# A change to a kernel

A Trainium2 kernel in raw Bass. Each change is traced through the code before it is run; then its result is given, and at the end why.

## The inputs

From the reference program:

~~~python
kernel_name = 'mk_vit_tower_d4_tok_img768_r4_85742b'
~~~

The reference program's inputs, by name, type and shape:

~~~text
x: float32 [64, 64, 64, 3]
L0_tok_W: float32 [768, 192]
L0_tok_b: float32 [192]
L0_tok_pos_emb: float32 [16, 192]
L0_attn_delay_weights: int32 [1, 192]
L0_attn_membrane_potentials: float32 [1, 192]
L0_attn_decay_constant: float32 []
L0_attn_Wq: float32 [192, 192]
L0_attn_Wk: float32 [192, 192]
L0_attn_Wv: float32 [192, 192]
L0_attn_Wo: float32 [192, 192]
L0_attn_bo: float32 [192]
L0_ffn_router_w: float32 [8, 192]
L0_ffn_router_b: float32 [8]
L0_ffn_expert_w: float32 [8, 192, 192]
L0_ffn_expert_b: float32 [8, 192]
L1_attn_Wqkv: float32 [576, 192]
L1_attn_Wproj: float32 [192, 192]
L1_attn_bproj: float32 [192]
L1_attn_s_q: float32 []
L1_attn_s_k: float32 []
L1_attn_s_v: float32 []
L1_attn_s_attn: float32 []
L1_attn_s_after: float32 []
L1_ffn_attn_q: float32 [4, 192, 768]
L1_ffn_attn_k: float32 [4, 192, 768]
L1_ffn_attn_v: float32 [4, 192, 768]
L1_ffn_attn_o: float32 [4, 768, 192]
L1_ffn_ffn_wi: float32 [4, 192, 768]
L1_ffn_ffn_wo: float32 [4, 768, 192]
L1_ffn_ln1: float32 [4, 192]
L1_ffn_ln2: float32 [4, 192]
L1_ffn_ln_f: float32 [192]
L1_ffn_rel_emb: float32 [32, 12]
L1_ffn_gate_w: float32 [2, 192, 8]
L1_ffn_moe_w1: float32 [2, 8, 192, 768]
L1_ffn_moe_w2: float32 [2, 8, 768, 192]
L2_attn_Wq: float32 [192, 192]
L2_attn_bq: float32 [192]
L2_attn_Wk: float32 [192, 192]
L2_attn_bk: float32 [192]
L2_attn_Wv: float32 [192, 192]
L2_attn_bv: float32 [192]
L2_attn_Wo: float32 [192, 192]
L2_attn_bo: float32 [192]
L2_ffn_Wr: float32 [16, 192]
L2_ffn_W1: float32 [16, 192, 768]
L2_ffn_b1: float32 [16, 768]
L2_ffn_W2: float32 [16, 768, 192]
L2_ffn_b2: float32 [16, 192]
L3_attn_wq: float32 [192, 192]
L3_attn_bq: float32 [192]
L3_attn_wk: float32 [192, 192]
L3_attn_bk: float32 [192]
L3_attn_wv: float32 [192, 192]
L3_attn_bv: float32 [192]
L3_attn_wo: float32 [192, 192]
L3_attn_bo: float32 [192]
L3_ffn_router_w: float32 [16, 192]
L3_ffn_w1: float32 [192, 3072]
L3_ffn_w2: float32 [3072, 192]
~~~

## The kernel

This version passes the check below. Parts that the changes do not touch are left out, as marked.

~~~python
from contextlib import ExitStack
import concourse.bass as bass
from concourse import mybir
import numpy as np
ALU = mybir.AluOpType
ACT = mybir.ActivationFunctionType
# ... lines 7 to 12 stand in the diff
TOK = BATCH * SEQ
NT = TOK // P
CH = 96
HALF = 512
PATCH_CHUNKS = 8
FF = 768
FC = FF // P
HEADS = 12
HPU = 3
# ... lines 22 to 27 stand in the diff
def allocate(nc, ctx):
    k = Kern()
    k.nc = nc
    def sb(name, shape, dt=F32):
        return ctx.enter_context(nc.sbuf_tensor(name, shape, dt))
    def sem(name):
        return ctx.enter_context(nc.semaphore(name))
    k.bank = [ctx.enter_context(nc.psum_tensor(f"bank{i}", [P, HALF], F32)) for i in range(8)]
    k.h = sb("h", [P, NT, DIM])
    k.z = sb("z", [P, NT, DIM])
    k.xn = sb("xn", [P, NT, DIM])
# ... lines 39 to 44 left out
    k.lnw = sb("lnw", [CH, 2])
    k.ident = sb("ident", [P, P])
# ... lines 47 to 50 left out
    k.headmask = sb("headmask", [CH, 2, 6])
    k.rope = sb("rope", [CH, 4, SEQ])
    k.before = [sb(f"before{n}", [P, n_e, n_e]) for n, n_e in enumerate((8, 16, 16))]
    k.scal = sb("scal", [P, 8])
    k.feat = sb("feat", [CH, 9, 2])
    k.bias = sb("bias", [P, DIM])
    k.logits = sb("logits", [P, NT, 16])
    k.ex = sb("ex", [P, NT, 16])
    k.cw = sb("cw", [P, NT, 16])
    k.cwT = sb("cwT", [16, TOK])
    k.bout = sb("bout", [16, DIM])
    k.rb = sb("rb", [P, 16])
    k.wr = sb("wr", [CH, 2, 16])
    k.red = sb("red", [P, 4, NT])
# ... lines 65 to 70 stand in the diff
    k.wA = sb("wA", [P, 6 * FF])
# ... lines 72 to 78 stand in the diff
        k.sems.append(s)
# ... lines 80 to 86 stand in the diff
    assert len(k.sem_range) == len(nums)
    return k
def end_phase(k):
    k.nc.all_engine_barrier(sems_to_clear=k.sem_range)
def issue_loads(sp, k, loads):
    for dst, src in loads:
        sp.dma_start(dst, src).then_inc(k.loaded, 16)
    if loads:
        sp.wait_ge(k.loaded, 16 * len(loads))
def chain(eng, sem):
    count = [0]
    def link(ins, n=1):
        count[0] += 1
        ins.then_inc(sem, 1)
        eng.wait_ge(sem, count[0])
    return link
def load_phase(k, loads):
    with k.nc.Block(no_gpsimd_drain=True) as block:
        @block.sync
# ... lines 106 to 112 stand in the diff
            for j in range(HPU):
# ... lines 114 to 119 stand in the diff
    with nc.Block(no_gpsimd_drain=True) as block:
        @block.sync
        def _(sp):
            issue_loads(sp, k, loads)
        @block.tensor
        def _(pe):
            for t in range(NT):
                for c in range(PATCH_CHUNKS):
                    mm = pe.matmul(k.bank[t][:, 0:DIM], patches[:, c, t * P:(t + 1) * P], w[:, c, :],
                                   start=(c == 0), stop=(c == PATCH_CHUNKS - 1))
                mm.then_inc(k.turned, 1)
        @block.vector
        def _(dve):
            link = chain(dve, k.dve_step)
            link(dve.tensor_tensor(pos[:], pos[:], k.bias[:], ALU.add))
            for t in range(NT):
                dve.wait_ge(k.turned, t + 1)
                dve.tensor_tensor(k.h[:, t, :], k.bank[t][:, 0:DIM], pos[:], ALU.add)
    end_phase(k)
def norm_stats(k, dve, link, src, eps, rms):
# ... lines 140 to 146 left out
    if rms:
        link(dve.tensor_tensor(k.var[:], mean, mean, ALU.mult))
        link(dve.tensor_tensor(k.var[:], k.var[:], var, ALU.add))
        dve.tensor_scalar(k.var[:], k.var[:], eps, None, ALU.add).then_inc(k.std_in, 1)
    else:
        dve.tensor_scalar(k.var[:], var, eps, None, ALU.add).then_inc(k.std_in, 1)
    dve.wait_ge(k.std_out, 1)
    link(dve.reciprocal(k.rstd[:], k.std[:]))
def norm_phase(k, src, eps, rms=False, dst=None, loads=()):
# ... lines 156 to 161 left out
    with nc.Block(no_gpsimd_drain=True) as block:
        @block.sync
        def _(sp):
            issue_loads(sp, k, loads)
        @block.scalar
        def _(act):
            act.wait_ge(k.std_in, 1)
            act.activation(k.std[:], k.var[:], ACT.Sqrt).then_inc(k.std_out, 1)
            for n in range(2):
                act.wait_ge(k.turned, 4 * (n + 1))
                if rms:
                    act.activation(out_T(0, n), bank_of(0, n), ACT.Copy, scale=k.lnw[:, 0:1])
                else:
                    act.activation(out_T(0, n), bank_of(0, n), ACT.Copy)
        @block.vector
        def _(dve):
            link = chain(dve, k.dve_step)
            norm_stats(k, dve, link, src, eps, rms)
            for t in range(NT):
                if rms:
                    ins = dve.tensor_scalar(k.xn[:, t, :], src[:, t, :], k.rstd[:, t:t + 1], None, ALU.mult)
                else:
                    ins = dve.tensor_scalar(k.xn[:, t, :], src[:, t, :], k.mv[:, t, 0:1], k.rstd[:, t:t + 1],
                                            ALU.subtract, ALU.mult)
                ins.then_inc(k.normed, 1)
            for n in range(2):
                dve.wait_ge(k.turned, 4 * (n + 1))
# ... lines 189 to 193 left out
        def _(pe):
            for t in range(NT):
                pe.wait_ge(k.normed, t + 1)
                for c in range(2):
                    mm = pe.transpose(k.bank[2 * (t // 4) + c][0:CH, (t % 4) * P:(t % 4 + 1) * P],
                                      k.xn[:, t, c * CH:(c + 1) * CH], k.ident[:])
                mm.then_inc(k.turned, 1)
    end_phase(k)
def final_norm_phase(k, eps):
    with k.nc.Block(no_gpsimd_drain=True) as block:
        @block.scalar
        def _(act):
            act.wait_ge(k.std_in, 1)
            act.activation(k.std[:], k.var[:], ACT.Sqrt).then_inc(k.std_out, 1)
        @block.vector
        def _(dve):
            link = chain(dve, k.dve_step)
            norm_stats(k, dve, link, k.z, eps, True)
            for t in range(NT):
                last = dve.scalar_tensor_tensor(k.xn[:, t, :], k.z[:, t, :], k.rstd[:, t:t + 1], k.bias[:],
                                                ALU.mult, ALU.mult)
            link(last)
            dve.tensor_tensor(k.h[:], k.h[:], k.xn[:], ALU.add)
    end_phase(k)
def attention_phase(k, units, width, dim, units_per_bank, heads_in, score, masks, value, ctx_out, prep=None,
# ... lines 219 to 228 left out
    with nc.Block(no_gpsimd_drain=True) as block:
        @block.sync
        def _(sp):
            issue_loads(sp, k, loads)
        @block.gpsimd
        def _(pool):
            if prep is not None:
                for u in range(units):
                    if u >= 3:
                        pool.wait_ge(k.scores, u - 2)
                    prep(pool, u, kmask[u % 3]).then_inc(k.masked_k, 1)
# ... lines 240 to 272 left out
        def _(act):
            for u in range(units):
                act.wait_ge(k.max_done, u + 1)
                if u >= P_RING:
                    act.wait_ge(k.p_turned, u - P_RING + 1)
                for j in range(width):
                    ins = act.activation(pbuf[u % P_RING][:, j * P:(j + 1) * P], s_bank(u)[:, j * P:(j + 1) * P],
                                         ACT.Exp, bias=k.nmax[:, u, j:j + 1], accum_out=k.rsum[:, u, j:j + 1])
                ins.then_inc(k.exp_done, 1)
        @block.vector
        def _(dve):
            link = chain(dve, k.dve_step)
            for s in range(units + 4):
# ... lines 286 to 296 left out
                if u >= 0 and u % units_per_bank == units_per_bank - 1:
                    b = u // units_per_bank
                    first = b * units_per_bank
# ... lines 300 to 305 left out
def out_projection_phase(k, tiles, chunks, rows, ctx, w, dst, bias, loads=()):
    nc = k.nc
    per_bank = min(chunks, 3)
    nb = chunks // per_bank
    def turn_bank(i, c):
        return k.bank[(i % 2) * nb + c // per_bank][0:rows, (c % per_bank) * P:(c % per_bank + 1) * P]
    with nc.Block(no_gpsimd_drain=True) as block:
        @block.sync
        def _(sp):
            issue_loads(sp, k, loads)
        @block.gpsimd
        def _(pool):
            if bias is not None:
                for t in tiles:
                    pool.tensor_tensor(dst[:, t, :], dst[:, t, :], bias[:], ALU.add).then_inc(k.pool_step, 1)
# ... lines 321 to 350 left out
        def _(dve):
            for i, t in enumerate(tiles):
                if bias is not None:
                    dve.wait_ge(k.pool_step, i + 1)
                dve.wait_ge(k.pv_done, i + 1)
                dve.tensor_tensor(dst[:, t, :], k.bank[4 + i % 2][:, 0:DIM], dst[:, t, :],
                                  ALU.add).then_inc(k.evacuated_v, 1)
# ... lines 358 to 366 left out
def narrow_heads_attention(k, qT, kT, v, maskb, ctx, loads=()):
# ... lines 368 to 379 left out
def rope_projection_phase(k, w, biases, rope, qT, kT, v, loads=()):
# ... lines 381 to 386 left out
    with nc.Block(no_gpsimd_drain=True) as block:
        @block.sync
        def _(sp):
            issue_loads(sp, k, loads)
# ... lines 391 to 422 left out
        def _(pool):
            for i, (which, m, n) in enumerate(jobs):
                pool.wait_ge(k.evacuated_v, 2 * i + 2)
                pool.tensor_tensor((qT, kT)[which][:, m, n * HALF:(n + 1) * HALF], k.tmp[i % 2][0:CH, 0, :],
                                   k.tmp[i % 2][0:CH, 1, :], ALU.add).then_inc(k.pool_step, 1)
    end_phase(k)
def delay_bits_phase(k, delays, mem):
    with k.nc.Block(no_gpsimd_drain=True) as block:
# ... lines 431 to 446 left out
def delay_phase(k, dT, loads):
    steps = (16, 8, 4, 2, 1)
    widths = (31, 23, 19, 17, 16)
    with k.nc.Block(no_gpsimd_drain=True) as block:
        @block.sync
        def _(sp):
            issue_loads(sp, k, loads)
        @block.scalar
        def _(act):
            for i in range(5):
                for c in range(2):
                    if i:
                        act.wait_ge(k.evacuated_v, 2 * (i - 1) + c + 1)
                    act.activation(k.moved[:, c, :, 0:widths[i]],
                                   k.xe[:, c, :, steps[i]:steps[i] + widths[i]], ACT.Copy,
                                   scale=k.bit[:, i, c:c + 1]).then_inc(k.evacuated_a, 1)
        @block.vector
        def _(dve):
            for i in range(5):
                for c in range(2):
                    dve.wait_ge(k.evacuated_a, 2 * i + c + 1)
                    stay = k.xe[:, c, :, 0:widths[i]]
                    out = stay if i < 4 else dT[:, c, :].rearrange("p (b s) -> p b s", s=SEQ)
                    dve.scalar_tensor_tensor(out, stay, k.nbit[:, i, c:c + 1], k.moved[:, c, :, 0:widths[i]],
                                             ALU.mult, ALU.add).then_inc(k.evacuated_v, 1)
    end_phase(k)
def l0_projection_phase(k, w, dT, qT, kT, v):
    jobs = [(which, m, n) for which in range(2) for m in range(2) for n in range(2)]
    with k.nc.Block(no_gpsimd_drain=True) as block:
        @block.tensor
        def _(pe):
            for i, (which, m, n) in enumerate(jobs):
# ... lines 479 to 481 left out
                mm.then_inc(k.turned, 1)
            for t in range(NT):
# ... lines 484 to 487 left out
                mm.then_inc(k.turned, 1)
        @block.scalar
        def _(act):
            for i, (which, m, n) in enumerate(jobs):
                if i == 4:
                    act.wait_ge(k.half_sum, 1)
                act.wait_ge(k.turned, i + 1)
                src = k.bank[i][0:CH, :]
# ... lines 496 to 498 left out
                else:
                    act.activation(kT[:, m, n * HALF:(n + 1) * HALF], src, ACT.Identity, scale=float(DIM ** -0.5),
                                   bias=k.mp[:, m:m + 1]).then_inc(k.evacuated_a, 1)
        @block.vector
        def _(dve):
# ... lines 504 to 510 left out
            dve.tensor_scalar(k.mp[:], k.mp[:], 0.1, None, ALU.mult).then_inc(k.half_sum, 1)
            for i in range(NT // 2):
                dve.wait_ge(k.turned, len(jobs) + 2 * i + 2)
                dve.tensor_copy(v[:, 2 * i:2 * i + 2, :].rearrange("p t d -> p (t d)"), k.bank[i][:, 0:2 * DIM])
    end_phase(k)
def l0_attention(k, qT, kT, v, ctx):
# ... lines 517 to 521 left out
                               kT[:, c, t * P:(t + 1) * P], start=False, stop=(j == 1 and c == 1))
        return mm
    def ctx_out(b, bank, inv):
        return (bank.rearrange("p (t d) -> p t d", t=2), ctx[:, 2 * b:2 * b + 2, :],
                inv.rearrange("p u j -> p (u j)").unsqueeze(2).broadcast_to([P, 2, DIM]))
# ... lines 527 to 533 stand in the diff
    with nc.Block(no_gpsimd_drain=True) as block:
        @block.sync
        def _(sp):
            issue_loads(sp, k, loads)
        @block.tensor
        def _(pe):
            for t in range(NT):
                for c in range(2):
# ... lines 542 to 547 stand in the diff
                    mm = pe.transpose(k.bank[1 + t // 4][0:n_e, (t % 4) * P:(t % 4 + 1) * P], cw[:, t, :],
                                      k.ident[:])
                mm.then_inc(k.turned, 1)
        @block.scalar
        def _(act):
            act.wait_ge(k.std_in, 1)
            act.activation(ex, ex, ACT.Exp).then_inc(k.std_out, 1)
            if want_T:
                act.wait_ge(k.turned, 2)
                for n in range(2):
                    act.activation(k.cwT[0:n_e, n * HALF:(n + 1) * HALF], k.bank[1 + n][0:n_e, :], ACT.Copy)
        @block.vector
        def _(dve):
            link = chain(dve, k.dve_step)
            dve.wait_ge(k.turned, 1)
# ... lines 563 to 574 left out
            a, b = (x[:].rearrange("p (t e f) -> p t e f", t=NT, f=n_e) for x in
                    (k.rank_a[:, 0:NT * n_e * n_e], k.rank_b[:, 0:NT * n_e * n_e]))
            dve.tensor_tensor(a, other, mine, ALU.is_gt)
            link(dve.tensor_tensor(b, other, mine, ALU.is_equal))
# ... lines 579 to 584 stand in the diff
            if norm != "all":
                link(dve.tensor_reduce(k.red[:, 2, :], cw, AX_X, ALU.add))
            if norm == "probs":
                link(dve.scalar_tensor_tensor(k.red[:, 2, :], k.red[:, 1, :], 1e-9, k.red[:, 2, :],
                                              ALU.mult, ALU.add))
            den = k.red[:, 1, :] if norm == "all" else k.red[:, 2, :]
# ... lines 591 to 596 stand in the diff
    with k.nc.Block(no_gpsimd_drain=True) as block:
        @block.sync
        def _(sp):
            issue_loads(sp, k, loads)
        @block.tensor
        def _(pe):
            i = 0
            for t in range(NT):
                for p in range(pairs + 1):
                    if i >= 8:
                        pe.wait_ge(k.evacuated_v, i - 7)
# ... lines 608 to 614 left out
                    mm.then_inc(k.turned, 1)
                    i += 1
        @block.vector
        def _(dve):
            link = chain(dve, k.dve_step)
            i = 0
            for t in range(NT):
                for p in range(pairs + 1):
                    dve.wait_ge(k.turned, i + 1)
                    if p == 0:
                        link(dve.tensor_tensor(k.h[:, t, :], k.bank[i % 8][:, 0:DIM], k.h[:, t, :], ALU.add))
                    else:
                        for s in range(2):
                            e = 2 * (p - 1) + s
                            link(dve.scalar_tensor_tensor(k.h[:, t, :], k.bank[i % 8][:, s * DIM:(s + 1) * DIM],
                                                          k.cw[:, t, e:e + 1], k.h[:, t, :], ALU.mult, ALU.add))
# ... lines 631 to 655 stand in the diff
    units = 2 * slots
    n_g = len(groups)
    per_bank = min(n_g, 2)
    banks = 4 * (n_g // per_bank)
# ... lines 660 to 662 left out
    def first(pe, r, u):
# ... lines 664 to 666 left out
        for m in range(FC):
            g = (r * units + u) * FC + m
            pe.wait_ge(k.hid_step, g + 1)
# ... lines 670 to 672 left out
            mm.then_inc(k.l1_done, 1)
    def second(pe, r, u):
        s = u // 2
        pe.wait_ge(k.hid_step, 4 + (r * units + u + 1) * FC)
        for t in range(4):
            for b in range(n_g // per_bank):
                i = t * (n_g // per_bank) + b
                pe.wait_ge(k.acc_step, start - 4 * per_bank + ((r * units + u) * banks + i + 1) * per_bank)
# ... lines 681 to 686 left out
                mm.then_inc(k.l2_done, 1)
    with nc.Block(no_gpsimd_drain=True) as block:
        @block.sync
        def _(sp):
            for s in range(slots):
                sp.sem_inc(k.w_loaded[s], 16)
            if rounds > 1:
                with sp.Fori(0, rounds - 1) as r:
                    for s in range(slots):
                        sp.wait_ge(k.acc_step, start + (r * units + 2 * (s + 1)) * unit_steps)
                        w1, w2, b1 = expert(2 * r + 2 + s)
                        sp.dma_start(k.w1[s][:], w1).then_inc(k.w_loaded[s], 16)
                        sp.dma_start(k.w2[s][:], w2).then_inc(k.w_loaded[s], 16)
# ... lines 700 to 705 stand in the diff
                first(pe, r, 0)
                for u in range(units):
                    if u + 1 < units:
                        first(pe, r, u + 1)
# ... lines 710 to 716 left out
        def _(act):
            act.sem_inc(k.hid_step, 4)
            def body(r):
                for u in range(units):
                    act.wait_ge(k.acc_step, (r * units + u + 1) * unit_steps)
                    for m in range(FC):
                        act.wait_ge(k.l1_done, (r * units + u) * FC + m + 1)
                        src = k.bank[(u * FC + m) % 4][:]
                        if use_b1:
                            ins = act.activation(k.hT[u % 2][:, m, :], src, func, bias=k.b1[u // 2][:, m:m + 1])
                        else:
                            ins = act.activation(k.hT[u % 2][:, m, :], src, func)
                        ins.then_inc(k.hid_step, 1)
# ... lines 730 to 735 left out
        def _(dve):
            dve.sem_inc(k.acc_step, start)
            def body(r):
                for u in range(units):
                    for t in range(4):
                        tile = 4 * (u % 2) + t
                        for b in range(n_g // per_bank):
                            i = t * (n_g // per_bank) + b
                            dve.wait_ge(k.l2_done, (r * units + u) * banks + i + 1)
                            for j in range(per_bank):
                                step = ((r * units + u) * banks + i) * per_bank + j
                                dve.wait_ge(k.acc_step, start + step - (3 if n_g == 1 else 0))
                                src = k.bank[4 + (u * banks + i) % 4][:, j * DIM:(j + 1) * DIM]
                                out = dst[:, tile, :]
                                if weighted:
                                    col = (slots * r + u // 2) * n_g + b * per_bank + j
                                    ins = dve.scalar_tensor_tensor(out, src, k.cw[:, tile, bass.ds(col, 1)], out,
                                                                   ALU.mult, ALU.add)
                                else:
                                    ins = dve.tensor_tensor(out, src, out, ALU.add)
                                ins.then_inc(k.acc_step, 1)
# ... lines 757 to 762 left out
def quant_projection_phase(k, w, qi, ki, vi, loads=()):
    jobs = [(which, m, n) for which in range(2) for m in range(2) for n in range(2)]
    total = len(jobs) + NT // 2
    def place(i):
# ... lines 767 to 771 left out
    with k.nc.Block(no_gpsimd_drain=True) as block:
        @block.sync
        def _(sp):
            issue_loads(sp, k, loads)
        @block.tensor
        def _(pe):
            for i in range(total):
                if i >= 8:
                    pe.wait_ge(k.evacuated_v, i - 7)
# ... lines 781 to 794 left out
        def _(dve):
            link = chain(dve, k.dve_step)
            link(dve.reciprocal(k.rscal[:], k.scal[:, 0:6]))
            for i in range(total):
                bank, rows, cols, col, _ = place(i)
# ... lines 800 to 809 left out
        def _(pool):
            for i in range(total):
                _, rows, cols, _, dst = place(i)
                pool.wait_ge(k.quant_a, i + 1)
                pool.tensor_scalar(dst, k.tmp[i % 2][0:rows, 1, 0:cols], -ROUND, None, ALU.add).then_inc(k.pool_step, 1)
    end_phase(k)
def quant_attention_phase(k, qi, ki, vi, ctx, loads=()):
    nc = k.nc
    units = 4 * NT
    with nc.Block(no_gpsimd_drain=True) as block:
        @block.sync
        def _(sp):
            issue_loads(sp, k, loads)
        @block.gpsimd
        def _(pool):
            for u in range(units):
                t, g = u // 4, u % 4
                h0 = HPU * (g % 2)
                if u >= 3:
                    pool.wait_ge(k.scores, u - 2)
                q = qi[:, g // 2, t * P:(t + 1) * P].unsqueeze(1).broadcast_to([CH, HPU, P])
                mask = k.headmask[:, 0, h0:h0 + HPU].unsqueeze(2).broadcast_to([CH, HPU, P])
                pool.tensor_tensor(k.kmaskb[u % 3][:], q, mask, ALU.mult).then_inc(k.masked_k, 1)
# ... lines 833 to 856 left out
        def _(act):
            act.wait_ge(k.half_sum, 1)
            for u in range(units):
                act.wait_ge(k.scores, u + 1)
                if u >= 2:
                    act.wait_ge(k.max_done, u - 1)
                act.activation(k.tmp[u % 2][:, 0, 0:HPU * P], k.bank[u % 4][:, 0:HPU * P], ACT.Copy,
                               scale=k.qscale[:, 0:1]).then_inc(k.exp_done, 1)
        @block.vector
        def _(dve):
# ... lines 867 to 875 left out
            def quantise(u):
                a, b = k.tmp[u % 2][:, 0, 0:HPU * P], k.tmp[u % 2][:, 1, 0:HPU * P]
                dve.wait_ge(k.exp_done, u + 1)
                ins = dve.scalar_tensor_tensor(b, a, k.rscal[:, C_SATTN:C_SATTN + 1], blk, ALU.mult, ALU.mult)
# ... lines 880 to 901 left out
def t5_bias_phase(k, bias16, full):
    with k.nc.Block(no_gpsimd_drain=True) as block:
# ... lines 904 to 917 left out
def t5_projection_phase(k, w, qT, kT, v, loads=()):
    jobs = [(which, m, n) for n in range(2) for which in range(2) for m in range(FC)]
    total = len(jobs) + 2 * NT
    with k.nc.Block(no_gpsimd_drain=True) as block:
        @block.sync
        def _(sp):
            issue_loads(sp, k, loads)
        @block.tensor
        def _(pe):
            for i in range(total):
                if i >= 8:
                    pe.wait_ge(k.evacuated_a if i % 2 == 0 else k.evacuated_v, (i - 8) // 2 + 1)
# ... lines 930 to 939 left out
                mm.then_inc(k.turned, 1)
        def evacuate(eng, parity, copy, done):
            for i in range(parity, total, 2):
                eng.wait_ge(k.turned, i + 1)
                if i < len(jobs):
                    which, m, n = jobs[i]
                    ins = copy((qT, kT)[which][:, m, n * HALF:(n + 1) * HALF], k.bank[i % 8][:])
                else:
                    t = (i - len(jobs)) // 2
                    ins = copy(v[:, t, parity * FF // 2:(parity + 1) * FF // 2], k.bank[i % 8][:, 0:FF // 2])
                ins.then_inc(done, 1)
        @block.scalar
        def _(act):
            evacuate(act, 0, lambda o, i: act.activation(o, i, ACT.Copy), k.evacuated_a)
        @block.vector
        def _(dve):
            evacuate(dve, 1, dve.tensor_copy, k.evacuated_v)
    end_phase(k)
def t5_attention(k, qT, kT, v, loads=()):
# ... lines 959 to 968 left out
    def masks(u):
        _, m0, odd = parts(u)
        first = 2 * m0 + odd
# ... lines 972 to 976 left out
    def ctx_out(b, bank, inv):
        t, m0 = b // 2, 3 * (b % 2)
        dst = qT[:, m0:m0 + 3, t * P:(t + 1) * P].rearrange("p m (o d) -> p o m d", o=2)
        return (bank.rearrange("p (o m d) -> p o m d", o=2, m=3), dst,
                inv.unsqueeze(3).broadcast_to([P, 2, 3, 64]))
    attention_phase(k, 4 * NT, HPU, 64, 2, None, score, masks, value, ctx_out, loads=loads)
# ... lines 983 to 992 stand in the diff
            return [(wA6, a[name][:, 0:5]), (woA, a[name][:, 5]), (k.bias[:], a[bias_name])]
        def expert_slots(w1, w2, b1, base=0):
            loads = []
            for s in range(2):
                loads += [(k.w1[s][:], w1(base + s)), (k.w2[s][:], w2(base + s))]
                if b1 is not None:
                    loads.append((k.b1[s][:], b1(base + s)))
            return loads
        with stage() as st:
            patches = tensor(st, "patches", [CH, PATCH_CHUNKS, TOK])
# ... lines 1003 to 1015 stand in the diff
            with stage() as sub:
                k.xe = tensor(sub, "xe", [CH, 2, BATCH, 3 * SEQ])
                k.moved = tensor(sub, "moved", [CH, 2, BATCH, 31])
                k.shift = tensor(sub, "shift", [CH, 2])
# ... lines 1020 to 1072 left out
        with stage() as st:
# ... lines 1074 to 1082 left out
            with nc.Fori(0, 2) as r:
                for j in range(2):
# ... lines 1085 to 1102 left out
                                             wo5, k.z, None)
                    with stage() as sub:
                        k.hT = [tensor(sub, f"t5_hT{j}{i}", [P, FC, HALF]) for i in range(2)]
                        k.rank_a = tensor(sub, f"t5_ra{j}", [P, NT * 64])
# ... lines 1107 to 1119 stand in the diff
            return store(k, out)
        for level in (2, 3):
            with stage() as st:
                qT = tensor(st, f"l{level}_qT", [CH, 2, TOK])
# ... lines 1124 to 1138 left out
            if stop <= 2 * level + 1:
                return store(k, out)
            with stage() as st:
                with stage() as sub:
# ... lines 1143 to 1162 stand in the diff
                return store(k, out)
def t5_start_phase(k):
    with k.nc.Block(no_gpsimd_drain=True) as block:
        @block.vector
        def _(dve):
            dve.tensor_copy(k.z[:], k.xn[:])
    end_phase(k)
def store(k, out):
    with k.nc.Block(no_gpsimd_drain=True) as block:
        @block.sync
        def _(sp):
            sp.dma_start(out, k.h[:]).then_inc(k.stored, 16)
            sp.wait_ge(k.stored, 16)
# ... lines 1176 to 1183 left out
def rows(v):
    v = np.asarray(v).reshape(1, -1)
    return np.repeat(v, P, axis=0)
def columns(v):
    return np.asarray(v).reshape(2, CH).T
def lay_out(i):
# ... lines 1190 to 1192 left out
    a["patches"] = x.transpose(1, 0, 2)
    a["wtok"] = i["L0_tok_W"].reshape(PATCH_CHUNKS, CH, DIM).transpose(1, 0, 2)
    a["pos"] = np.concatenate([i["L0_tok_pos_emb"]] * (P // SEQ), axis=0)
    a["btok"] = rows(i["L0_tok_b"])
# ... lines 1197 to 1202 stand in the diff
    a["headmask"] = np.stack([head, head * np.float32(0.25)], axis=1)
    pos = np.arange(SEQ, dtype=np.float32)
    inv2 = (1.0 / 10000.0 ** (np.arange(0, 16, 2, dtype=np.float32) / 16)).astype(np.float32)
    ang2 = pos[None, :] * inv2[:, None]
# ... lines 1207 to 1267 left out
    w1, w2 = i["L3_ffn_w1"][:, cols], i["L3_ffn_w2"][cols]
# ... lines 1269 to 1283 left out
~~~

## The check

Each version is built for the chip and then run in the instruction-level simulator with its race detector on. The run must end, and the outputs must be finite and agree with the reference within bounds. A version can fail by a data race, a semaphore race, a deadlock, NaN or inf, wrong values, a read of memory that it has not written, or a refusal by the build. The simulator fills memory that was never written with NaN and refuses most reads of bytes that still belong to an earlier tile.

## Change 1, to the kernel above

~~~diff
--- before.py
+++ after.py
@@ -7,6 +7,7 @@
 F32 = mybir.dt.float32
 BF16 = mybir.dt.bfloat16
 I32 = mybir.dt.int32
+U32 = mybir.dt.uint32
 AX_X = mybir.AxisListType.X
 P = 128
 BATCH, SEQ, DIM = 64, 16, 192
@@ -22,6 +23,10 @@
 BIG = 2.0 ** 100
 ROUND = 1.5 * 2.0 ** 23
 S_RING, PT_RING, O_RING, P_RING = 3, 2, 3, 3
+X_SLOTS, W_SLOTS, O_SLOTS = 3, 3, 3
+def blocks_for(n_e):
+    return (2 * TOK + n_e * (P - 1)) // P
+NB_MAX = blocks_for(16)
 C_DECAY, C_SQ, C_SK, C_SV, C_SATTN, C_SAFTER = range(6)
 class Kern:
     pass
@@ -65,6 +70,19 @@
     k.nmax = sb("nmax", [P, 32, HPU])
     k.rsum = sb("rsum", [P, 32, HPU])
     k.rinv = sb("rinv", [P, 32, HPU])
+    k.tri = sb("tri", [P, P], BF16)
+    k.onesb = sb("onesb", [P, P], BF16)
+    k.iota = sb("iota", [P, NB_MAX])
+    k.sel = sb("sel", [P, 2, NT, 16])
+    k.selb = sb("selb", [P, NT * 16], BF16)
+    k.base = sb("base", [P, NT, 16])
+    k.picked = sb("picked", [P, 2, NT, 16])
+    k.plan = sb("plan", [P, 4, 16])
+    k.place = sb("place", [P, 2, NT])
+    k.place_i = sb("place_i", [P, 2, NT], U32)
+    k.gate = sb("gate", [P, 2, NT])
+    k.owner_f = sb("owner_f", [P, NB_MAX])
+    k.owner = sb("owner", [P, NB_MAX], I32)
     k.w1 = [sb(f"w1_{s}", [CH, 2, FF]) for s in range(2)]
     k.w2 = [sb(f"w2_{s}", [P, FC, DIM]) for s in range(2)]
     k.b1 = [sb(f"b1_{s}", [P, FC]) for s in range(2)]
@@ -72,7 +90,11 @@
     names = ("loaded", "dve_step", "pool_step", "normed", "std_in", "std_out", "turned", "evacuated_a",
              "evacuated_v", "scores", "max_done", "exp_done", "p_turned", "pt_copied", "pv_done", "o_copied",
              "masked_k", "l1_done", "hid_step", "l2_done", "acc_step", "w_free0", "w_free1",
-             "w_loaded0", "w_loaded1", "half_sum", "quant_a", "stored")
+             "w_loaded0", "w_loaded1", "half_sum", "quant_a", "stored", "sent", "owner_known",
+             "rows_turned", "rows_copied", "counted", "chosen")
+    names += tuple(f"x_loaded{i}" for i in range(X_SLOTS))
+    names += tuple(f"w1_loaded{i}" for i in range(W_SLOTS)) + tuple(f"w2_loaded{i}" for i in range(W_SLOTS))
+    names += tuple(f"row_in{t}" for t in range(NT)) + tuple(f"back{o}" for o in range(O_SLOTS))
     k.sems = []
     for n in names:
         s = sem(n)
@@ -80,7 +102,11 @@
     (k.loaded, k.dve_step, k.pool_step, k.normed, k.std_in, k.std_out, k.turned, k.evacuated_a,
      k.evacuated_v, k.scores, k.max_done, k.exp_done, k.p_turned, k.pt_copied, k.pv_done, k.o_copied,
      k.masked_k, k.l1_done, k.hid_step, k.l2_done, k.acc_step, w_free0, w_free1,
-     w_loaded0, w_loaded1, k.half_sum, k.quant_a, k.stored) = k.sems
+     w_loaded0, w_loaded1, k.half_sum, k.quant_a, k.stored, k.sent, k.owner_known,
+     k.rows_turned, k.rows_copied, k.counted, k.chosen, *rest) = k.sems
+    k.x_loaded, rest = rest[:X_SLOTS], rest[X_SLOTS:]
+    k.w1_loaded, k.w2_loaded, rest = rest[:W_SLOTS], rest[W_SLOTS:2 * W_SLOTS], rest[2 * W_SLOTS:]
+    k.row_in, k.back = rest[:NT], rest[NT:]
     k.w_free, k.w_loaded = [w_free0, w_free1], [w_loaded0, w_loaded1]
     nums = [s.num for s in k.sems]
     k.sem_range = range(min(nums), max(nums) + 1)
@@ -106,7 +132,7 @@
         def _(sp):
             issue_loads(sp, k, loads)
     end_phase(k)
-def masks_phase(k, causal01):
+def masks_phase(k, causal01, tri01, zero):
     with k.nc.Block(no_gpsimd_drain=True) as block:
         @block.vector
         def _(dve):
@@ -114,6 +140,15 @@
                 dve.tensor_scalar(k.maskb[:, j, :], k.blk[:, j, :], -1.0, BIG, ALU.add, ALU.mult)
                 dve.tensor_scalar(k.causalb[:, j, :], causal01[:], -1.0, BIG, ALU.add, ALU.mult)
             dve.tensor_copy(k.identb[:], k.ident[:])
+            dve.tensor_copy(k.tri[:], tri01[:])
+            dve.memset(k.onesb[:], 1.0)
+            dve.memset(zero[:], 0.0).then_inc(k.dve_step, 1)
+        @block.sync
+        def _(sp):
+            sp.wait_ge(k.dve_step, 1)
+            sp.dma_start(k.rows_in.rearrange("(b p) d -> p b d", p=P),
+                         zero[:].unsqueeze(1).broadcast_to([P, NB_MAX, DIM])).then_inc(k.stored, 16)
+            sp.wait_ge(k.stored, 16)
     end_phase(k)
 def embed_phase(k, patches, w, pos, loads):
     nc = k.nc
@@ -527,7 +562,7 @@
     attention_phase(k, NT // 2, 2, DIM, 1, None, score,
                     lambda u: [k.maskb[:, 0:2, :].rearrange("p j q -> p (j q)")],
                     lambda u, j: v[:, 2 * u + j, :], ctx_out)
-def router_phase(k, n_e, top, norm, before, has_bias, want_T, loads=()):
+def router_phase(k, n_e, top, norm, before, has_bias, want_T, loads=(), sparse=False):
     nc = k.nc
     lg, ex = k.logits[:, :, 0:n_e], k.ex[:, :, 0:n_e]
     cw = k.cw[:, :, 0:n_e]
@@ -542,6 +577,17 @@
                     mm = pe.matmul(k.bank[0][:, t * n_e:(t + 1) * n_e], k.xT[:, c, t * P:(t + 1) * P],
                                    k.wr[:, c, 0:n_e], start=(c == 0), stop=(c == 1))
             mm.then_inc(k.turned, 1)
+            if sparse:
+                pe.wait_ge(k.chosen, 1)
+                for t in range(NT):
+                    mm = pe.matmul(k.bank[4][:, 0:n_e], k.onesb[:], k.selb[:, t * n_e:(t + 1) * n_e],
+                                   start=(t == 0), stop=(t == NT - 1))
+                mm.then_inc(k.counted, 1)
+                width = NT * n_e
+                for s in range(NT):
+                    mm = pe.matmul(k.bank[3][:, s * n_e:width], (k.onesb if s else k.tri)[:],
+                                   k.selb[:, 0:width - s * n_e], start=(s == 0), stop=(s == NT - 1))
+                mm.then_inc(k.counted, 1)
             if want_T:
                 pe.wait_ge(k.normed, 1)
                 for t in range(NT):
@@ -579,6 +625,12 @@
             link(dve.tensor_tensor(b, b, earlier, ALU.mult))
             link(dve.tensor_tensor(a, a, b, ALU.add))
             link(dve.tensor_reduce(cw, a, AX_X, ALU.add))
+            if sparse:
+                dve.tensor_scalar(k.selb[:, 0:NT * n_e].rearrange("p (t e) -> p t e", e=n_e), cw, float(top), None,
+                                  ALU.is_lt).then_inc(k.chosen, 1)
+                for c in range(2):
+                    link(dve.tensor_scalar(k.sel[:, c, :, 0:n_e], cw, float(c), None, ALU.is_equal))
+                plan_blocks(k, dve, link, n_e, before)
             dve.wait_ge(k.std_out, 1)
             link(dve.tensor_reduce(k.red[:, 1, :], ex, AX_X, ALU.add))
             link(dve.scalar_tensor_tensor(cw, cw, float(top), ex, ALU.is_lt, ALU.mult))
@@ -591,6 +643,186 @@
             link(dve.reciprocal(k.red[:, 3, :], den))
             dve.tensor_tensor(cw, cw, k.red[:, 3, :].unsqueeze(2).broadcast_to([P, NT, n_e]),
                               ALU.mult).then_inc(k.normed, 1)
+            if sparse:
+                dve.wait_ge(k.normed, 1)
+                for c in range(2):
+                    link(dve.tensor_tensor(k.picked[:, c, :, 0:n_e], k.sel[:, c, :, 0:n_e], cw, ALU.mult))
+                    link(dve.tensor_reduce(k.gate[:, c, :], k.picked[:, c, :, 0:n_e], AX_X, ALU.add))
+    end_phase(k)
+def plan_blocks(k, dve, link, n_e, before):
+    nb = blocks_for(n_e)
+    used, first, end = (k.plan[:, i, 0:n_e] for i in range(3))
+    dve.wait_ge(k.counted, 1)
+    link(dve.tensor_scalar(used, k.bank[4][:, 0:n_e], 1.0 / P, (P - 1.0) / (2 * P), ALU.mult, ALU.add))
+    link(dve.tensor_scalar(used, used, ROUND, None, ALU.add))
+    link(dve.tensor_scalar(used, used, -ROUND, None, ALU.add))
+    square = k.rank_a[:, 0:n_e * n_e].rearrange("p (e f) -> p e f", f=n_e)
+    link(dve.tensor_tensor(square, used.unsqueeze(1).broadcast_to([P, n_e, n_e]), before[:], ALU.mult))
+    link(dve.tensor_reduce(first, square, AX_X, ALU.add))
+    dve.wait_ge(k.counted, 2)
+    base = k.base[:, :, 0:n_e]
+    link(dve.scalar_tensor_tensor(base, first.unsqueeze(1).broadcast_to([P, NT, n_e]), float(P),
+                                  k.bank[3][:, 0:NT * n_e].rearrange("p (t e) -> p t e", e=n_e), ALU.mult, ALU.add))
+    for c in range(2):
+        link(dve.tensor_tensor(k.picked[:, c, :, 0:n_e], k.sel[:, c, :, 0:n_e], base, ALU.mult))
+        link(dve.tensor_reduce(k.place[:, c, :], k.picked[:, c, :, 0:n_e], AX_X, ALU.add))
+    link(dve.tensor_copy(k.place_i[:], k.place[:]))
+    link(dve.tensor_tensor(end, first, used, ALU.add))
+    passed = k.rank_b[:, 0:nb * n_e].rearrange("p (b e) -> p b e", e=n_e)
+    link(dve.tensor_tensor(passed, end.unsqueeze(1).broadcast_to([P, nb, n_e]),
+                           k.iota[:, 0:nb].unsqueeze(2).broadcast_to([P, nb, n_e]), ALU.is_le))
+    link(dve.tensor_reduce(k.owner_f[:, 0:nb], passed, AX_X, ALU.add))
+    link(dve.tensor_scalar(k.owner[:, 0:nb], k.owner_f[:, 0:nb], float(n_e - 1), None, ALU.min))
+def send_rows(pool, k):
+    for c in range(2):
+        for t in range(NT):
+            pool.indirect_dma_start(k.rows_in, bass.IndirectOffsetOnAxis(ap=k.place_i[:, c, t:t + 1], axis=0),
+                                    k.xn[:, t, :], None).then_inc(k.sent, 16)
+    pool.wait_ge(k.sent, 16 * 2 * NT)
+def expert_blocks_phase(k, n_e, func, dst, expert, use_b1=False, send=False, bias=False, scaled=False):
+    nc = k.nc
+    nb = blocks_for(n_e)
+    extra = 1 if send else 0
+    with nc.Block(no_gpsimd_drain=True) as block:
+        @block.sync
+        def _(sp):
+            for b in range(nb):
+                s, x = b % W_SLOTS, b % X_SLOTS
+                e = sp.value_load(k.owner[0:1, b:b + 1], min_val=0, max_val=n_e - 1)
+                w1, w2, b1 = expert(e)
+                if b >= W_SLOTS:
+                    sp.wait_ge(k.l1_done, 2 * (b - W_SLOTS + 1))
+                    if use_b1:
+                        sp.wait_ge(k.hid_step, b - W_SLOTS + 1)
+                sp.dma_start(k.ew1[s][:], w1).then_inc(k.w1_loaded[s], 16)
+                if use_b1:
+                    sp.dma_start(k.eb1[s][:], b1).then_inc(k.w1_loaded[s], 16)
+                if send and b == 0:
+                    sp.wait_ge(k.owner_known, 1)
+                if b >= X_SLOTS:
+                    sp.wait_ge(k.rows_turned, b - X_SLOTS + 1)
+                sp.dma_start(k.xg[x][:], k.rows_in[b * P:(b + 1) * P, :]).then_inc(k.x_loaded[x], 16)
+                if b >= W_SLOTS:
+                    sp.wait_ge(k.l2_done, b - W_SLOTS + 1)
+                sp.dma_start(k.ew2[s][:], w2).then_inc(k.w2_loaded[s], 16)
+        @block.gpsimd
+        def _(pool):
+            if send:
+                send_rows(pool, k)
+                pool.sem_inc(k.owner_known, 1)
+            for b in range(nb):
+                pool.wait_ge(k.evacuated_v, b + 1)
+                pool.dma_start(k.rows_out[b * P:(b + 1) * P, :], k.og[b % O_SLOTS][:]).then_inc(k.back[b % O_SLOTS], 16)
+            for o in range(O_SLOTS):
+                pool.wait_ge(k.back[o], 16 * len(range(o, nb, O_SLOTS)))
+            for t in range(NT):
+                for c in range(2):
+                    pool.indirect_dma_start(k.gg[:, t, c, :], None, k.rows_out[0:nb * P, :],
+                                            bass.IndirectOffsetOnAxis(ap=k.place_i[:, c, t:t + 1], axis=0)
+                                            ).then_inc(k.row_in[t], 16)
+            for t in range(NT):
+                pool.wait_ge(k.row_in[t], 32)
+            pool.dma_reset(k.sem_range)
+        @block.tensor
+        def _(pe):
+            def turn(b):
+                pe.wait_ge(k.x_loaded[b % X_SLOTS], 16 * (b // X_SLOTS + 1))
+                if b >= 2:
+                    pe.wait_ge(k.rows_copied, b - 1)
+                for c in range(2):
+                    mm = pe.transpose(k.bank[b % 2][0:CH, c * P:(c + 1) * P],
+                                      k.xg[b % X_SLOTS][:, c * CH:(c + 1) * CH], k.ident[:])
+                mm.then_inc(k.rows_turned, 1)
+            def first(b):
+                s = b % W_SLOTS
+                pe.wait_ge(k.rows_copied, b + 1)
+                pe.wait_ge(k.w1_loaded[s], (32 if use_b1 else 16) * (b // W_SLOTS + 1))
+                if b >= 2:
+                    pe.wait_ge(k.hid_step, b - 1)
+                for m in range(FC):
+                    for c in range(2):
+                        mm = pe.matmul(k.bank[2 + 2 * (b % 2) + m // 4][:, (m % 4) * P:(m % 4 + 1) * P],
+                                       k.ew1[s][:, c, m * P:(m + 1) * P], k.xgT[b % 2][:, c, :],
+                                       start=(c == 0), stop=(c == 1))
+                    if m in (3, FC - 1):
+                        mm.then_inc(k.l1_done, 1)
+            def second(b):
+                s = b % W_SLOTS
+                pe.wait_ge(k.hid_step, b + 1)
+                pe.wait_ge(k.w2_loaded[s], 16 * (b // W_SLOTS + 1))
+                if b >= 2:
+                    pe.wait_ge(k.evacuated_v, b - 1)
+                for m in range(FC):
+                    mm = pe.matmul(k.bank[6 + b % 2][:, 0:DIM], k.hg[b % 2][:, m, :], k.ew2[s][:, m, :],
+                                   start=(m == 0), stop=(m == FC - 1))
+                mm.then_inc(k.l2_done, 1)
+            if bias:
+                for t in range(NT):
+                    if t >= 2:
+                        pe.wait_ge(k.acc_step, t - 1)
+                    pe.matmul(k.bank[6 + t % 2][:, 0:DIM], k.cwT[0:n_e, t * P:(t + 1) * P], k.bout[0:n_e, :],
+                              start=True, stop=True).then_inc(k.turned, 1)
+                pe.wait_ge(k.acc_step, NT)
+            turn(0)
+            for b in range(nb + 1):
+                if b < nb:
+                    first(b)
+                if b + 1 < nb:
+                    turn(b + 1)
+                if b >= 1:
+                    second(b - 1)
+        @block.scalar
+        def _(act):
+            for b in range(nb):
+                src = [k.bank[2 + 2 * (b % 2) + i] for i in range(2)]
+                act.wait_ge(k.l1_done, 2 * b + 1)
+                if b >= 2:
+                    act.wait_ge(k.l2_done, b - 1)
+                if use_b1:
+                    for m in range(FC):
+                        if m == 4:
+                            act.wait_ge(k.l1_done, 2 * b + 2)
+                        ins = act.activation(k.hg[b % 2][:, m, :], src[m // 4][:, (m % 4) * P:(m % 4 + 1) * P], func,
+                                             bias=k.eb1[b % W_SLOTS][:, m:m + 1])
+                else:
+                    act.activation(k.hg[b % 2][:, 0:4, :].rearrange("p m q -> p (m q)"), src[0][:], func)
+                    act.wait_ge(k.l1_done, 2 * b + 2)
+                    ins = act.activation(k.hg[b % 2][:, 4:FC, :].rearrange("p m q -> p (m q)"), src[1][:, 0:2 * P], func)
+                ins.then_inc(k.hid_step, 1)
+        @block.vector
+        def _(dve):
+            link = chain(dve, k.dve_step)
+            if bias:
+                link(dve.tensor_tensor(dst[:], dst[:], k.xn[:], ALU.add))
+                for t in range(NT):
+                    dve.wait_ge(k.turned, t + 1)
+                    dve.tensor_tensor(dst[:, t, :], k.bank[6 + t % 2][:, 0:DIM], dst[:, t, :],
+                                      ALU.add).then_inc(k.acc_step, 1)
+            for b in range(nb + 1):
+                if b < nb:
+                    dve.wait_ge(k.rows_turned, b + 1)
+                    if b >= 2:
+                        dve.wait_ge(k.l1_done, 2 * (b - 1))
+                    if scaled:
+                        dve.tensor_scalar(k.xgT[b % 2][:, 0, :], k.bank[b % 2][0:CH, 0:P], k.lnw[:, 0:1], None, ALU.mult)
+                        dve.tensor_scalar(k.xgT[b % 2][:, 1, :], k.bank[b % 2][0:CH, P:2 * P], k.lnw[:, 1:2], None,
+                                          ALU.mult).then_inc(k.rows_copied, 1)
+                    else:
+                        dve.tensor_copy(k.xgT[b % 2][:].rearrange("p c q -> p (c q)"),
+                                        k.bank[b % 2][0:CH, 0:2 * P]).then_inc(k.rows_copied, 1)
+                if b >= 1:
+                    o = b - 1
+                    dve.wait_ge(k.l2_done, o + 1)
+                    if o >= O_SLOTS:
+                        dve.wait_ge(k.back[o % O_SLOTS], 16 * (o // O_SLOTS))
+                    dve.tensor_copy(k.og[o % O_SLOTS][:], k.bank[6 + o % 2][:, 0:DIM]).then_inc(k.evacuated_v, 1)
+            if bias:
+                dve.wait_ge(k.acc_step, NT)
+            for t in range(NT):
+                dve.wait_ge(k.row_in[t], 32)
+                for c in range(2):
+                    link(dve.scalar_tensor_tensor(dst[:, t, :], k.gg[:, t, c, :], k.gate[:, c, t:t + 1], dst[:, t, :],
+                                                  ALU.mult, ALU.add))
     end_phase(k)
 def linear_experts_phase(k, w, n_e, loads=()):
     pairs = n_e // 2
@@ -631,25 +863,8 @@
                     dve.sem_inc(k.evacuated_v, 1)
                     i += 1
     end_phase(k)
-def bias_experts_phase(k, n_e, add_xn, loads=()):
-    with k.nc.Block(no_gpsimd_drain=True) as block:
-        @block.sync
-        def _(sp):
-            issue_loads(sp, k, loads)
-        @block.tensor
-        def _(pe):
-            for t in range(NT):
-                pe.matmul(k.bank[t][:, 0:DIM], k.cwT[0:n_e, t * P:(t + 1) * P], k.bout[0:n_e, :],
-                          start=True, stop=True).then_inc(k.turned, 1)
-        @block.vector
-        def _(dve):
-            link = chain(dve, k.dve_step)
-            link(dve.tensor_tensor(k.h[:], k.h[:], k.xn[:], ALU.add))
-            for t in range(NT):
-                dve.wait_ge(k.turned, t + 1)
-                dve.tensor_tensor(k.h[:, t, :], k.bank[t][:, 0:DIM], k.h[:, t, :], ALU.add)
-    end_phase(k)
-def hidden_phase(k, n_e, func, dst, expert, groups=((0, 1, 2, 3, 4, 5),), weighted=True, use_b1=False, loads=()):
+def hidden_phase(k, n_e, func, dst, expert, groups=((0, 1, 2, 3, 4, 5),), weighted=True, use_b1=False, loads=(),
+                 send=False):
     nc = k.nc
     slots = min(2, n_e)
     rounds = n_e // slots
@@ -700,6 +915,11 @@
                         if use_b1:
                             sp.dma_start(k.b1[s][:], b1).then_inc(k.w_loaded[s], 16)
             issue_loads(sp, k, loads)
+        @block.gpsimd
+        def _(pool):
+            if send:
+                send_rows(pool, k)
+                pool.dma_reset(k.sem_range)
         @block.tensor
         def _(pe):
             def body(r):
@@ -983,10 +1203,21 @@
 def build(nc, a, out, stop=99):
     with ExitStack() as ctx:
         k = allocate(nc, ctx)
+        k.rows_in = nc.dram_tensor("rows_in", (NB_MAX * P, DIM), F32, kind="Internal").ap()
+        k.rows_out = nc.dram_tensor("rows_out", (NB_MAX * P, DIM), F32, kind="Internal").ap()
         def stage():
             return ExitStack()
         def tensor(stack, name, shape, dt=F32):
             return stack.enter_context(nc.sbuf_tensor(name, shape, dt))
+        def block_buffers(stack, name):
+            k.xg = [tensor(stack, f"{name}_xg{i}", [P, DIM]) for i in range(X_SLOTS)]
+            k.xgT = [tensor(stack, f"{name}_xgT{i}", [CH, 2, P]) for i in range(2)]
+            k.hg = [tensor(stack, f"{name}_hg{i}", [P, FC, P]) for i in range(2)]
+            k.og = [tensor(stack, f"{name}_og{i}", [P, DIM]) for i in range(O_SLOTS)]
+            k.gg = tensor(stack, f"{name}_gg", [P, NT, 2, DIM])
+            k.ew1 = [tensor(stack, f"{name}_ew1{i}", [CH, 2, FF]) for i in range(W_SLOTS)]
+            k.ew2 = [tensor(stack, f"{name}_ew2{i}", [P, FC, DIM]) for i in range(W_SLOTS)]
+            k.eb1 = [tensor(stack, f"{name}_eb1{i}", [P, FC]) for i in range(W_SLOTS)]
         wA6 = k.wA[0:CH, 0:5 * 2 * DIM].rearrange("p (w c n) -> p w c n", w=5, c=2)
         woA = k.wA[0:CH, 5 * 2 * DIM:6 * 2 * DIM].rearrange("p (c n) -> p c n", c=2)
         def attention_loads(name, bias_name):
@@ -1003,13 +1234,15 @@
             wtok = tensor(st, "wtok", [CH, PATCH_CHUNKS, DIM])
             pos = tensor(st, "pos", [P, DIM])
             causal01 = tensor(st, "causal01", [P, P])
+            tri01 = tensor(st, "tri01", [P, P])
+            zero = tensor(st, "zero", [P, DIM])
             load_phase(k, [(patches[:], a["patches"]), (wtok[:], a["wtok"]), (pos[:], a["pos"]),
                            (k.bias[:], a["btok"]), (k.ident[:], a["ident"]), (k.blk[:], a["blk"]),
-                           (causal01[:], a["causal"]), (k.headmask[:], a["headmask"]), (k.rope[:], a["rope"]),
+                           (causal01[:], a["causal"]), (tri01[:], a["tri"]), (k.iota[:], a["iota"]), (k.headmask[:], a["headmask"]), (k.rope[:], a["rope"]),
                            (k.before[0][:], a["before8"]), (k.before[1][:], a["before16"]),
                            (k.before[2][:], a["before16p"]), (k.scal[:], a["scal"]), (k.feat[:], a["feat"]),
                            (k.wr[:, :, 0:8], a["l0_wr"]), (k.rb[:, 0:8], a["l0_rb"])])
-            masks_phase(k, causal01)
+            masks_phase(k, causal01, tri01, zero)
             embed_phase(k, patches, wtok, pos, [(wA6[:, 0:3], a["l0_w"][:, 0:3]), (woA, a["l0_w"][:, 3])])
         with stage() as st:
             dT = tensor(st, "dT", [CH, 2, TOK])
@@ -1107,13 +1340,14 @@
                         k.rank_b = tensor(sub, f"t5_rb{j}", [P, NT * 64])
                         norm_phase(k, k.z, 1e-6, rms=True,
                                    loads=[(k.wr[:, :, 0:8], a["t5_gate"][r])] if j == 1 else [])
-                        hidden_phase(k, 1, ACT.Relu, k.z, None, weighted=False)
                         if j == 1:
-                            router_phase(k, 8, 2, "top", k.before[0], False, False,
-                                         loads=expert_slots(lambda e: a["t5_moe1"][r * 8 + e],
-                                                            lambda e: a["t5_moe2"][r * 8 + e], None))
-                            hidden_phase(k, 8, ACT.Gelu, k.z,
-                                         lambda e: (a["t5_moe1"][r * 8 + e], a["t5_moe2"][r * 8 + e], None))
+                            router_phase(k, 8, 2, "top", k.before[0], False, False, sparse=True)
+                        hidden_phase(k, 1, ACT.Relu, k.z, None, weighted=False, send=(j == 1))
+                    if j == 1:
+                        with stage() as sub:
+                            block_buffers(sub, f"t5_{j}")
+                            expert_blocks_phase(k, 8, ACT.Gelu, k.z,
+                                                lambda e: (a["t5_moe1"][r * 8 + e], a["t5_moe2"][r * 8 + e], None), scaled=True)
             load_phase(k, [(k.bias[:], a["t5_lnf"])])
             final_norm_phase(k, 1e-6)
         if stop <= 4:
@@ -1143,20 +1377,18 @@
                     k.rank_a = tensor(sub, f"rank_a{level}", [P, NT * 256])
                     k.rank_b = tensor(sub, f"rank_b{level}", [P, NT * 256])
                     if level == 2:
-                        norm_phase(k, k.h, 1e-5,
-                                   loads=expert_slots(lambda e: a["l2_w1"][e], lambda e: a["l2_w2"][e],
-                                                      lambda e: a["l2_b1"][e]))
-                        router_phase(k, 16, 2, "all", k.before[1], False, True)
+                        norm_phase(k, k.h, 1e-5)
+                        router_phase(k, 16, 2, "all", k.before[1], False, True, sparse=True)
                     else:
                         norm_phase(k, k.h, 1e-5,
                                    loads=expert_slots(lambda e: a["l3_w1"][e], lambda e: a["l3_w2"][e], None))
                         router_phase(k, 16, 8, "top", k.before[2], False, False)
-                k.hT = [tensor(st, f"l{level}_hT{i}", [P, FC, HALF]) for i in range(2)]
                 if level == 2:
-                    bias_experts_phase(k, 16, True)
-                    hidden_phase(k, 16, ACT.Gelu, k.h, lambda e: (a["l2_w1"][e], a["l2_w2"][e], a["l2_b1"][e]),
-                                 use_b1=True)
+                    block_buffers(st, "l2")
+                    expert_blocks_phase(k, 16, ACT.Gelu, k.h, lambda e: (a["l2_w1"][e], a["l2_w2"][e], a["l2_b1"][e]),
+                                        use_b1=True, send=True, bias=True)
                 else:
+                    k.hT = [tensor(st, f"l{level}_hT{i}", [P, FC, HALF]) for i in range(2)]
                     hidden_phase(k, 4, ACT.Gelu_apprx_tanh, k.h, lambda e: (a["l3_w1"][e], a["l3_w2"][e], None),
                                  groups=((0,), (1,), (2, 3), (4, 5)))
             if level == 3 or stop <= 2 * level + 2:
@@ -1197,6 +1429,8 @@
     n = np.arange(P)
     same = (n[:, None] // SEQ == n[None, :] // SEQ)
     a["ident"] = np.eye(P, dtype=np.float32)
+    a["tri"] = (n[:, None] < n[None, :]).astype(np.float32)
+    a["iota"] = rows(np.arange(NB_MAX, dtype=np.float32))
     a["blk"] = np.repeat(same.astype(np.float32)[:, None, :], HPU, axis=1)
     a["causal"] = (same & (n[None, :] <= n[:, None])).astype(np.float32)
     head = (np.arange(CH)[:, None] // 16 == np.arange(6)[None, :]).astype(np.float32)
~~~

### Trace

1. Hunks in order.
 - Constants: `U32`, `X_SLOTS, W_SLOTS, O_SLOTS = 3, 3, 3`, `blocks_for`, `NB_MAX`.
 - `allocate`: thirteen SBUF tensors and 26 semaphores.
 - `masks_phase`: bf16 `tri` and `onesb`, and a zero fill of DRAM `rows_in`.
 - `router_phase`: counting matmuls in banks 4 and 3, then `sel`, `selb` and `gate`.
 - `plan_blocks`, `send_rows` and `expert_blocks_phase` are new; `bias_experts_phase` is removed.
 - `hidden_phase`: a Pool sender.
 - `build`: DRAM scratch, block buffers, T5 and level 2 rewired. `lay_out`: `tri` and `iota`.

2. Block bound. TOK = 64*16 = 1024, NT = 8. For 16 experts, (2048 + 2032)//128 = 31; for 8 experts, (2048 + 1016)//128 = 23. The sum of ceil(c/128) cannot exceed floor((2048 + 127*n_e)/128), so both bounds hold. `iota` is [128,31] and `owner` is 31 wide. `passed` needs 31*16 = 496 of 2048 floats in level 2 and 23*8 = 184 of 512 in T5. Both fit.

3. Rounding. `used = count/128 + 127/256`, then +ROUND and -ROUND in separate fp32 instructions. Count 0 gives 0.496 to 0; 1 gives 0.504 to 1; 128 gives 1.496 to 1; 129 gives 1.504 to 2. This is a correct ceiling, without ties.

4. Counts. `tri[k,m]` is 1 for k<m, so `tri.T @ selb` counts earlier rows in the same tile. For s=1, columns 16..127 receive `onesb` times tiles 0..6; s=7 adds tile 0 into tile 7. Tile t thus collects all tiles before it. `start` is set only at s=0, over the whole width, so every later column has its bit set and accumulates. `stop` at s=7 names only the last tile's columns; the Trainium skill says last_mm has no observable effect. Operands are bf16 on both sides, values 0 and 1, sums in fp32.

5. Could PE collide with DVE in the router? DVE reads bank 4 after `counted` 1 while PE writes bank 3; bank 3 is read after `counted` 2. Transposes use banks 1 and 2 and wait for `normed`. Bank 0 belongs to the logits. `selb` is read only after `chosen`. All separate.

6. `plan_blocks` data flow. `square` takes `rank_a` after the linked reduce into `cw`. Each RAW pair is linked. `base` has one PSUM input and one SBUF input, which is legal on VectorE. `place` is exact below 3968, and `place_i` is its uint32 copy. `owner` counts ends <= b and is clipped to n_e-1, so unused trailing blocks still name a valid expert. `sel` is saved before `cw` is overwritten by weights; `gate` waits `normed` 1, which DVE's own last operation raises. Is PE's wait on `normed` disturbed? It is monotone, so no.

7. Uninitialised memory. Padding rows of `rows_in` would be NaN, but `memset(zero)` increments `dve_step`, SP waits for it, writes all 31 blocks, and waits `stored` 16. Later padding rows hold finite old data. `rows_out` is gathered over 0:nb*P, and all nb blocks are stored first.

8. Sending. Sixteen scatters share `sent`, but the only wait is for 256, the full total. Destinations are distinct: different experts have different bases, and one row's two choices have different experts. T5 sends in the hidden phase, before a barrier. Level 2 raises `owner_known` after the wait, and SP waits for it before its first `xg` load.

9. SP slots. At b=3, `ew1[0]` waits `l1_done` 2 (first(0) complete), and `eb1[0]` also waits `hid_step` 1. `xg[0]` waits `rows_turned` 1; `ew2[0]` waits `l2_done` 1. At b=30 the values are 56, 28, 28, 28, each naming block 27. With `use_b1`, the two DMAs on `w1_loaded` are met by 32 per turn; the next pair cannot issue until first(b-3) has passed its wait, so shared increments cannot mix turns.

10. PE, ACT and DVE rings. turn(2) waits `rows_copied` 1, so bank 0 is free. first(2) waits `hid_step` 1, so banks 2 and 3 are free. second(2) waits `evacuated_v` 1, so bank 6 is free. DVE at b=2 waits `l1_done` 2 before `xgT[0]`; ACT at b=2 waits `l2_done` 1 before `hg[0]`. ACT reads bank 2 on `l1_done` 2b+1 while PE fills bank 3. These are different banks.

11. Is there a cycle? PE runs turn0, first0, turn1, first1, turn2, second0. DVE copies 0 and 1, raising `rows_copied` 2, before waiting `l2_done` 1; first1 therefore proceeds and second0 follows. SP before x3 needs `l2_done` for no block, since w2(2) has no wait; x4 is behind w2(3), needing second(0), which PE issues at b=1, ahead of turn(4) at b=3. At the end, b=nb runs only second(nb-1), and DVE's last trip matches it.

12. Outputs. `og[0]` at o=3 waits `back[0]` 16; Pool's store waits `evacuated_v`. Final waits are 16*11, 16*10 and 16*10 for nb=31. Gathers then start; each `row_in[t]` takes two DMAs and is awaited at 32, the full count. `dst` additions are linked.

13. Bias part. Banks 6 and 7 alternate, PE t>=2 waits `acc_step` t-1, and PE waits `acc_step` 8 before the expert work. The addition of `xn` and the scatter of `xn` both only read it. `cwT` is still made by `want_T=True`. The removed phase's two additions are both kept.

14. T5 order. The router now precedes `hidden_phase(k, 1, ...)`; the latter writes `k.z`, not `xn` or `xT`, and is unweighted, so `cw` is harmless. The router's removed loads served only the dense experts. `xn` in the rms path lacks the norm weight, and `scaled=True` applies `lnw` columns 0 and 1 per chunk. The lines loading `lnw` and `w1[0]` for this layer are left out.

15. Does `pool.dma_reset(k.sem_range)` disturb others? In `hidden_phase` it runs while PE and DVE still use counters, and in the block phase DVE may still be waiting on `row_in`. All Pool DMAs have been awaited by then. If the call touched counter values this would race; its body is not printed and the Trainium skill does not say. This remains a risk, as do the 31 `value_load` registers on SP.

16. Space. Block buffers add 2304+2048+6144+2304+12288+18432+13824+72 = 57416 bytes. They replace 24576 in level 2 after the rank tensors are gone. T5 attention already holds `qT`, `kT`, `v` of 24576 each (73728), judging by [P,6,1024], in what seems a separate stage. Permanent growth is about 4 KiB. The full total cannot be formed. Semaphores number 54.

17. Weighing. No ordering or arithmetic fault was found. The riskiest access is the padded read of `rows_in`, closed by the zero DMA and `sp.wait_ge(k.stored, 16)`, followed by the gather, closed by the `back` waits. The remaining doubt is `dma_reset` and register use. The forecast is a pass.

Verdict before the run: it passes the check (chance of passing: 77 in 100).

### Result

The version passed the check. It also gave the right result on a Trainium2 chip.

## Why change 1 passed

A near version failed with a semaphore race:

~~~text
SemaphoreRace: DVE (I-8162) waits for semaphore $129 back >= 16, which can be met by Pool (I-7290) (incremented it to 16) and also by Pool (I-7294) (incremented it to 48): on hardware the wait may pass after either.
~~~

From that version to this one (the hunks that bear on the fault; 3 others are left out):

~~~diff
--- before.py
+++ after.py
@@ -91,9 +91,9 @@
              "evacuated_v", "scores", "max_done", "exp_done", "p_turned", "pt_copied", "pv_done", "o_copied",
              "masked_k", "l1_done", "hid_step", "l2_done", "acc_step", "w_free0", "w_free1",
-             "w_loaded0", "w_loaded1", "half_sum", "quant_a", "stored", "sent", "back", "owner_known",
+             "w_loaded0", "w_loaded1", "half_sum", "quant_a", "stored", "sent", "owner_known",
              "rows_turned", "rows_copied", "counted", "chosen")
     names += tuple(f"x_loaded{i}" for i in range(X_SLOTS))
     names += tuple(f"w1_loaded{i}" for i in range(W_SLOTS)) + tuple(f"w2_loaded{i}" for i in range(W_SLOTS))
-    names += tuple(f"row_in{t}" for t in range(NT))
+    names += tuple(f"row_in{t}" for t in range(NT)) + tuple(f"back{o}" for o in range(O_SLOTS))
     k.sems = []
     for n in names:
@@ -103,8 +103,9 @@
      k.evacuated_v, k.scores, k.max_done, k.exp_done, k.p_turned, k.pt_copied, k.pv_done, k.o_copied,
      k.masked_k, k.l1_done, k.hid_step, k.l2_done, k.acc_step, w_free0, w_free1,
-     w_loaded0, w_loaded1, k.half_sum, k.quant_a, k.stored, k.sent, k.back, k.owner_known,
+     w_loaded0, w_loaded1, k.half_sum, k.quant_a, k.stored, k.sent, k.owner_known,
      k.rows_turned, k.rows_copied, k.counted, k.chosen, *rest) = k.sems
     k.x_loaded, rest = rest[:X_SLOTS], rest[X_SLOTS:]
-    k.w1_loaded, k.w2_loaded, k.row_in = rest[:W_SLOTS], rest[W_SLOTS:2 * W_SLOTS], rest[2 * W_SLOTS:]
+    k.w1_loaded, k.w2_loaded, rest = rest[:W_SLOTS], rest[W_SLOTS:2 * W_SLOTS], rest[2 * W_SLOTS:]
+    k.row_in, k.back = rest[:NT], rest[NT:]
     k.w_free, k.w_loaded = [w_free0, w_free1], [w_loaded0, w_loaded1]
     nums = [s.num for s in k.sems]
@@ -712,11 +713,15 @@
             for b in range(nb):
                 pool.wait_ge(k.evacuated_v, b + 1)
-                pool.dma_start(k.rows_out[b * P:(b + 1) * P, :], k.og[b % O_SLOTS][:]).then_inc(k.back, 16)
-            pool.wait_ge(k.back, 16 * nb)
+                pool.dma_start(k.rows_out[b * P:(b + 1) * P, :], k.og[b % O_SLOTS][:]).then_inc(k.back[b % O_SLOTS], 16)
+            for o in range(O_SLOTS):
+                pool.wait_ge(k.back[o], 16 * len(range(o, nb, O_SLOTS)))
             for t in range(NT):
                 for c in range(2):
-                    pool.indirect_dma_start(k.gg[:, t, c, :], None, k.rows_out,
+                    pool.indirect_dma_start(k.gg[:, t, c, :], None, k.rows_out[0:nb * P, :],
                                             bass.IndirectOffsetOnAxis(ap=k.place_i[:, c, t:t + 1], axis=0)
                                             ).then_inc(k.row_in[t], 16)
+            for t in range(NT):
+                pool.wait_ge(k.row_in[t], 32)
+            pool.dma_reset(k.sem_range)
         @block.tensor
         def _(pe):
@@ -799,11 +804,16 @@
                     if b >= 2:
                         dve.wait_ge(k.l1_done, 2 * (b - 1))
-                    dve.tensor_copy(k.xgT[b % 2][:].rearrange("p c q -> p (c q)"),
-                                    k.bank[b % 2][0:CH, 0:2 * P]).then_inc(k.rows_copied, 1)
+                    if scaled:
+                        dve.tensor_scalar(k.xgT[b % 2][:, 0, :], k.bank[b % 2][0:CH, 0:P], k.lnw[:, 0:1], None, ALU.mult)
+                        dve.tensor_scalar(k.xgT[b % 2][:, 1, :], k.bank[b % 2][0:CH, P:2 * P], k.lnw[:, 1:2], None,
+                                          ALU.mult).then_inc(k.rows_copied, 1)
+                    else:
+                        dve.tensor_copy(k.xgT[b % 2][:].rearrange("p c q -> p (c q)"),
+                                        k.bank[b % 2][0:CH, 0:2 * P]).then_inc(k.rows_copied, 1)
                 if b >= 1:
                     o = b - 1
                     dve.wait_ge(k.l2_done, o + 1)
                     if o >= O_SLOTS:
-                        dve.wait_ge(k.back, 16 * (o - O_SLOTS + 1))
+                        dve.wait_ge(k.back[o % O_SLOTS], 16 * (o // O_SLOTS))
                     dve.tensor_copy(k.og[o % O_SLOTS][:], k.bank[6 + o % 2][:, 0:DIM]).then_inc(k.evacuated_v, 1)
             if bias:
~~~

The easiest place to break is the reuse of the three `og` buffers. Pool issues each store after only `pool.wait_ge(k.evacuated_v, b + 1)`, so stores 0, 1 and 2 can be in flight together. In the near version all three increment one `back`. At o=3 DVE waits for 16 before overwriting `og[0]`. The message says that both I-7290 (to 16) and I-7294 (to 48) can meet that wait; these are likely stores 0 and 2.

The deciding rule comes from the message and from the Trainium skill's page on DMA. Transfers finish independently on up to 16 engines, so two in flight on one semaphore can fill each other's count, and each in-flight slot needs its own when a wait counts only some of them.

Here the store increments `k.back[b % O_SLOTS]` and DVE waits on `k.back[o % O_SLOTS]` for `16 * (o // O_SLOTS)`. At o=3 only store 0 can have incremented `back[0]`. Store 3 needs `evacuated_v` 4, which DVE raises only after that wait. The final waits are 176, 160 and 160 for nb=31, and 128, 128 and 112 for nb=23. `sent` is shared by sixteen scatters but awaited only at its full total, 256.

The trace in hindsight. The forecast was right. Step 12 decided it: `back[0]` at 16 for o=3, finals of 11, 10 and 10 stores. It checked the counts without saying why one shared `back` would race, and step 17 ranked the padded `rows_in` read as riskiest instead. The pass settles step 15's doubts about `dma_reset` and the `value_load` registers, and step 16's unformed space total; the correct result on the chip supports the same for hardware. Step 14 rested on left-out loads of `lnw` and `w1[0]`, step 15 on an unprinted body, and step 16 on guessed shapes and stages.

To carry over. When a change rotates DMA stores through several buffers, check that each buffer has its own completion semaphore, and that its next store cannot issue before the wait on the previous one has passed or the previous one has completed. A shared semaphore is sound for such stores when every increment that a wait does not count is ordered after that wait or after the increments it counts, as it is when the semaphore is awaited only at the full total.
